# A change to a kernel

A Trainium2 kernel in Tile. Each change is traced through the code before it is run; then its result is given, and at the end why.

## The inputs

The reference program's inputs, by name, type and shape:

~~~text
x: float32 [8, 256, 512]
ctx_2048: float32 [8, 256, 512]
mask_1x1xSxS2_fc1: float32 [1, 1, 256, 256]
mask_Bx1xSxS2_ff1: float32 [8, 1, 256, 256]
L0_xattn_w_q: float32 [512, 512]
L0_xattn_w_k: float32 [512, 512]
L0_xattn_w_v: float32 [512, 512]
L0_xattn_w_o: float32 [512, 512]
L0_xattn_alpha: float32 []
L1_xattn_Wqkv0: float32 [3072, 256]
L1_xattn_Wqkv1: float32 [3072, 256]
L1_xattn_Winj0: float32 [3072, 256]
L1_xattn_Winj1: float32 [3072, 256]
L1_xattn_Wo: float32 [256, 1024]
L1_xattn_bo: float32 [256]
L1_xattn_r_w_bias: float32 [16, 64]
L2_xattn_ln1_s: float32 [512]
L2_xattn_ln1_b: float32 [512]
L2_xattn_w_qkv: float32 [512, 1536]
L2_xattn_b_qkv: float32 [1536]
L2_xattn_w_ao: float32 [512, 512]
L2_xattn_b_ao: float32 [512]
L2_xattn_ln2_s: float32 [512]
L2_xattn_ln2_b: float32 [512]
L2_xattn_w_q: float32 [512, 512]
L2_xattn_b_q: float32 [512]
L2_xattn_w_kv: float32 [512, 1024]
L2_xattn_b_kv: float32 [1024]
L2_xattn_w_co: float32 [512, 512]
L2_xattn_b_co: float32 [512]
L2_xattn_ln3_s: float32 [512]
L2_xattn_ln3_b: float32 [512]
L2_xattn_w1: float32 [512, 2048]
L2_xattn_b1: float32 [2048]
L2_xattn_w2: float32 [2048, 512]
L2_xattn_b2: float32 [512]
L3_xattn_ln1_w: float32 [512]
L3_xattn_ln1_b: float32 [512]
L3_xattn_ln2_w: float32 [512]
L3_xattn_ln2_b: float32 [512]
L3_xattn_maa_x: float32 [512]
L3_xattn_maa_w1: float32 [512, 160]
L3_xattn_maa_w2: float32 [5, 32, 512]
L3_xattn_maa_stack: float32 [1, 5, 512]
L3_xattn_time_decay: float32 [512]
L3_xattn_td_w1: float32 [512, 64]
L3_xattn_td_w2: float32 [64, 512]
L3_xattn_u: float32 [32, 16, 1]
L3_xattn_Wr: float32 [512, 512]
L3_xattn_Wk: float32 [512, 512]
L3_xattn_Wv: float32 [512, 512]
L3_xattn_Wg: float32 [512, 512]
L3_xattn_Wo: float32 [512, 512]
L3_xattn_gn_w: float32 [512]
L3_xattn_gn_b: float32 [512]
L3_xattn_ffn_maa_k: float32 [512]
L3_xattn_ffn_maa_r: float32 [512]
L3_xattn_Wfk: float32 [512, 512]
L3_xattn_Wfr: float32 [512, 512]
L3_xattn_Wfv: float32 [512, 512]
~~~

## The kernel

This version passes the check below. Parts that the changes do not touch are left out, as marked.

~~~python
import math
from contextlib import ExitStack
from functools import partial
from itertools import chain
import numpy as _np
import concourse.bass as bass
import concourse.tile as tile
from concourse import mybir
from concourse._compat import with_exitstack
from concourse.masks import make_identity
F32 = mybir.dt.float32
F32R = mybir.dt.float32r
# ... lines 13 to 19 left out
H = 512
class K:
# ... lines 22 to 25 left out
    def hi(self, eng, dst, src):
# ... lines 27 to 29 left out
        elif eng == "v":
# ... lines 31 to 33 left out
    def lo(self, eng, dst, src, hi):
        nc = self.nc
        e = nc.vector if eng == "v" else nc.gpsimd
        e.tensor_tensor(dst, src, hi.bitcast(F32), ALU.subtract)
    def split(self, hi, lo, src, e1="a", e2="v"):
        self.hi(e1, hi, src)
        self.lo(e2, lo, src, hi)
# ... lines 41 to 46 left out
def layer0(k, B, ident, xn, xT, cT, wq, wk, wv, woT, alpha, zout):
    tc, nc = k.tc, k.nc
    scale = 1.0 / math.sqrt(H)
    with ExitStack() as ctx:
        wp = ctx.enter_context(tc.tile_pool(name="l0w", bufs=1, reuse_waits="tile"))
# ... lines 52 to 56 left out
        with tc.tile_pool(name="l0s", bufs=2, reuse_waits="tile") as sp:
            for (a, b, dh, dl) in ((wk, wq, MTh, MTl), (wv, woT, WVh, WVl)):
                hl = []
                for nm, src in (("a", a), ("b", b)):
                    f = sp.tile([P, 4, H], F32, tag="wf", name="wf")
                    nc.sync.dma_start(f, src.rearrange("(c p) h -> p c h", p=P))
                    h_ = sp.tile([P, 4, H], F32R, tag="wh" + nm, name="wh")
                    l_ = sp.tile([P, 4, H], F32R, tag="wl" + nm, name="wl")
                    for c in range(4):
                        k.split(h_[:, c], l_[:, c], f[:, c], "a", "v")
                    hl.append((h_, l_))
# ... lines 68 to 72 left out
        ip = ctx.enter_context(tc.tile_pool(name="l0i", bufs=2, reuse_waits="tile"))
        sp = ctx.enter_context(tc.tile_pool(name="l0t", bufs=2, reuse_waits="tile"))
        s2 = ctx.enter_context(tc.tile_pool(name="l0sm", bufs=3, reuse_waits="tile"))
        pp = ctx.enter_context(tc.tile_pool(name="l0p", bufs=2, space=PSUM, reuse_waits="tile"))
        for bp in range(B // 2):
            b0 = 2 * bp
            xc = {}
            for nm, src in (("c", cT), ("x", xT)):
# ... lines 81 to 83 left out
                h_ = ip.tile([P, 4, 2, SH], F32R, tag=nm + "h", name="inh")
                l_ = ip.tile([P, 4, 2, SH], F32R, tag=nm + "l", name="inl")
                for c in range(4):
                    k.split(h_[:, c], l_[:, c], f[:, c], "p", "p")
                xc[nm] = (h_, l_)
# ... lines 89 to 95 left out
            for bb in range(2):
# ... lines 97 to 103 left out
                S = pp.tile([P, 2, SH], F32, tag="S", name="S")
# ... lines 105 to 119 left out
                T = pp.tile([P, 2, SH], F32, tag="T", name="T")
                for st in range(2):
                    for it in range(2):
                        nc.tensor.transpose(T[:, st, it * P:it * P + P], Pm[:, it, st * P:st * P + P], ident)
                Th = s2.tile([P, 2, SH], F32R, name="Th"); Tl = s2.tile([P, 2, SH], F32R, name="Tl")
                k.split(Th, Tl, T)
# ... lines 126 to 134 left out
def layer1(k, B, ident, z, u, w, woT, bo, rwb, zout):
    tc, nc = k.tc, k.nc
    NP = 8
    NU = (B // 2) * NP
    ET = mybir.EngineType
    with ExitStack() as ctx:
# ... lines 141 to 179 left out
        def acts(bp, q):
            d = A[bp]
            f, c = d["f", q], q % 2
            h_ = zp.tile([P, 2, 512], F32R, tag=f"{q}h", name="zh")
            l_ = zp.tile([P, 2, 512], F32R, tag=f"{q}l", name="zl")
            k.split(h_, l_, f, "a", "v" if q % 2 or bp == 0 else "p")
            d[q] = h_, l_
# ... lines 187 to 200 left out
        def gemm(un, t, i, part):
# ... lines 202 to 215 left out
            if i == 0:
                if t == 0:
                    d["X1"], d["X2"] = xp.tile([P, 2, 2, 512], F32R, tag="X1", name="X1"), X2s[un % 2]
                elif t == 1:
# ... lines 220 to 232 left out
            def rest():
# ... lines 234 to 239 left out
                if i == 1:
                    a_, b_ = (d["X2"][0:64], d["X1"][0:64]) if t == 0 else (d["K1"][64:128], d["K1"][0:64])
                    for bb in range(2):
                        k.hi("p", a_[:, bb], b_[:, bb].bitcast(F32))
            posts.append((act, rest if t < 2 else None))
        def turn_v(un, bb):
# ... lines 246 to 250 left out
            posts.append((lambda: nc.scalar.copy(v, ps), None))
# ... lines 252 to 279 left out
        def pv(un, g):
# ... lines 281 to 292 left out
            elif j > 1:
                nc.vector.tensor_tensor(d["Q", bb], d["Q", bb], Pt, ALU.add)
            if j == 3:
                av = d["av", bb] = ap_.tile([P, 512], F32, tag="av", name="av", bufs=3)
                posts.append((lambda: nc.scalar.copy(av, pav), None))
# ... lines 298 to 303 left out
        def sums(un):
# ... lines 305 to 317 left out
            posts.append((spread, None))
# ... lines 319 to 353 left out
        def outproj(un, bb, ot):
# ... lines 355 to 359 left out
            posts.append((lambda: nc.vector.tensor_tensor(acc[:, ot, bb], acc[:, ot, bb], po, ALU.add), None))
        def centre(bp, bb):
# ... lines 362 to 374 left out
            posts.append((None, post))
        def variance(bp, bb):
# ... lines 377 to 383 left out
            posts.append((None, lambda: nc.vector.tensor_copy(d["va"][:, 4 * bb:4 * bb + 4], ps)))
# ... lines 385 to 393 left out
        def normed(bp, bb):
# ... lines 395 to 402 left out
            posts.append((None, post))
# ... lines 404 to 417 left out
        for un in range(-1, NU + 1):
            cur, nxt, prv = 0 <= un < NU, un + 1 < NU, un >= 1
            end, last = un == NU, un == NU - 1
            bp = (un - 2) // NP
            done = un >= 2 and (un - 2) % NP == NP - 1 and not end
            for s in range(16):
# ... lines 424 to 431 left out
                if prv and s == 0:
                    pv(un - 1, 7)
                    posts.pop()[0]()
# ... lines 435 to 459 left out
                if prv and not end:
# ... lines 461 to 465 left out
                    if s in (9, 12):
                        heads(un - 1, s // 12, "av" if last else "ap")
                    if s in (11, 12, 14, 15):
                        outproj(un - 1, s // 14, s % 2 if s > 12 else s - 11)
# ... lines 470 to 476 left out
                if un >= 3 and (un - 3) % NP == NP - 1 and not end and s < 5:
                    if s % 2:
                        spread_dev((un - 3) // NP, s // 2)
                    elif s:
                        normed((un - 3) // NP, s // 4)
                if un + 2 < NU:
                    if s in (4, 10, 14):
                        weights(un + 2, {4: 1, 10: 0, 14: 2}[s])
                    if s in (2, 7):
                        load_w(un + 2, s // 7 * 2)
                if un + 3 < NU and s == 12:
                    load_w(un + 3, 1)
                if cur and s == 3:
                    load_wo(un)
                if un + 2 < NU:
                    if (un + 2) % NP == 0:
                        b1 = (un + 2) // NP
                        if s in (5, 6):
                            raw(b1, s - 5)
                        if s >= 12:
                            acts(b1, s - 12)
                        if s in (12, 13):
                            raw(b1, s - 10)
                if last:
                    if s == 10:
                        sums_now(un, 0)
                    if s == 13:
                        sums_now2(un, 0)
                        wo_split(un)
                if end:
                    bp = NU // NP - 1
                    if s == 0:
                        sums_now(un - 1, 1)
                        heads(un - 1, 0, "av")
                        outproj(un - 1, 0, 0)
                        outproj(un - 1, 0, 1)
                    if s == 1:
                        sums_now2(un - 1, 1)
                        heads(un - 1, 1, "av")
                        centre(bp, 0)
                        outproj(un - 1, 1, 0)
                        outproj(un - 1, 1, 1)
                    if s == 2:
                        variance(bp, 0)
                    if s == 3:
                        centre(bp, 1)
                    if s == 4:
                        variance(bp, 1)
                    if s == 5:
                        deviation(bp)
                        for bb in range(2):
                            spread_dev(bp, bb)
                            normed(bp, bb)
def ln_rows(k, pool, dst, src, n):
    nc = k.nc
    mv = pool.tile([P, n, 2], F32, tag="mv", name="mv")
    for i in range(n):
        st = pool.tile([P, 6], F32, tag="st", name="st")
        nc.vector.bn_stats(st, src[i])
        nc.vector.bn_aggr(mv[:, i], st)
    sd = pool.tile([P, n], F32, tag="sd", name="sd")
    nc.scalar.activation(sd, mv[:, :, 1], AF.Sqrt, bias=k.eps)
    rd = pool.tile([P, n], F32, tag="rd", name="rd")
    nc.vector.reciprocal(rd, sd)
    for i in range(n):
        nc.vector.tensor_scalar(dst[i], src[i], mv[:, i, 0:1], rd[:, i:i + 1], ALU.subtract, ALU.mult)
def attention(k, B, ident, xin, xout, wq, wk, wv, wo, bq, bk, bv, bo, lns, lnb, mask, kvT):
    tc, nc = k.tc, k.nc
    HD = 32
    scale = 1.0 / math.sqrt(HD)
    self_kv = kvT is None
    NB = B // 2
    with ExitStack() as ctx:
        E = ctx.enter_context
        sp = E(tc.tile_pool(name="atp", bufs=4, reuse_waits="tile"))
        ip = E(tc.tile_pool(name="ati", bufs=1, reuse_waits="tile"))
        sm = E(tc.tile_pool(name="atm", bufs=4, reuse_waits="tile"))
        cp = E(tc.tile_pool(name="atc", bufs=1, reuse_waits="tile"))
        hl = E(tc.tile_pool(name="ath", bufs=1, reuse_waits="tile"))
        cp2 = E(tc.tile_pool(name="atd", bufs=1, reuse_waits="tile"))
        qp = E(tc.tile_pool(name="atq", bufs=2, reuse_waits="tile"))
        xp = E(tc.tile_pool(name="atx", bufs=2, reuse_waits="tile"))
        pg = E(tc.tile_pool(name="atg", bufs=2, space=PSUM, reuse_waits="tile"))
# ... lines 560 to 566 stand in the diff
            for bb in range(2):
                nc.sync.dma_start(xi[:, 2 * bb:2 * bb + 2], xin[2 * bp + bb].rearrange("(t p) e -> p t e", p=P))
        def load_mask(b):
            key = b if mask.shape[0] > 1 else 0
            if key not in masks:
                m = xp.tile([P, 2, SH], F32, tag="mk", name="mk", bufs=min(2, mask.shape[0]))
                nc.sync.dma_start(m, mask[key].rearrange("(t p) j -> p t j", p=P))
                masks[key] = [m]
            masks[b] = masks[key]
        def mask_term(b):
            if len(masks[b]) == 1:
                c = xp.tile([P, 2, SH], F32, tag="mc", name="mc", bufs=min(2, mask.shape[0]))
                nc.vector.tensor_scalar(c, masks[b][0], 1.0, 10000.0 / scale, ALU.subtract, ALU.mult)
                masks[b].append(c)
        load_in(0)
        def col(nm, a):
            t = ip.tile([P, 4], F32, name=nm)
            nc.sync.dma_start(t, a)
            return t
        s_, b_ = col("lns", lns), col("lnb", lnb)
        def pre(eng, ins):
            if eng in k.mark:
                tc.add_manual_dep(k.mark[eng], getattr(ins, "ins", ins).name, mybir.DependencyInfo(mybir.DependencyClass.NoSync, mybir.DependencyReason.DATA))
        def weight(nm, src, bias, normed):
            h_, l_ = W[nm] = [(cp2 if nm == "v" else cp).tile([P, 4, H], F32R, name="w" + nm + e) for e in "hl"]
            s3 = src.rearrange("(c p) n -> p c n", p=P)
            B_[nm] = col("b" + nm, bias)
            W["f", nm] = []
            for c0 in (0, 2):
                f = sp.tile([P, 2, H], F32, tag="T", name="wst")
                nc.sync.dma_start(f, s3[:, c0:c0 + 2])
                for c in (c0, c0 + 1):
                    x = f[:, c - c0]
                    W["f", nm].append(x)
                    if normed:
                        ins = nc.scalar.activation(h_[:, c], x, AF.Identity, scale=s_[:, c:c + 1])
                        low = nc.vector.scalar_tensor_tensor(l_[:, c], x, s_[:, c:c + 1], h_[:, c].bitcast(F32), ALU.mult, ALU.subtract)
                    else:
                        ins = nc.scalar.copy(h_[:, c], x)
                        k.lo("p", l_[:, c], x, h_[:, c])
                    if nm != "v":
                        pre("a", ins)
                        if normed:
                            pre("v", low)
        def lift(nm):
            ps = pg.tile([P, 4], F32, tag="g", name="lift")
            for t in range(4):
                for c in range(4):
                    nc.tensor.matmul(ps[:, t:t + 1], W["f", nm][c][:, t * P:t * P + P], b_[:, c:c + 1], start=(c == 0), stop=(c == 3))
            nc.vector.tensor_tensor(B_[nm], B_[nm], ps, ALU.add)
        W, B_ = {}, {}
        W = {}
        def stats(bp, tks):
            d = S[bp]
            if "mv" not in d:
                d["mv"] = sm.tile([P, 4, 2], F32, tag="mv", name="mv", bufs=2)
            for tk in tks:
                st = sm.tile([P, 6], F32, tag="st", name="st")
                for ins in (nc.vector.bn_stats(st, d["xi"][:, tk]), nc.vector.bn_aggr(d["mv"][:, tk], st)):
                    if bp == 0:
                        pre("v", ins)
        def deviation(bp):
            d = S[bp]
            d["sd"] = sm.tile([P, 4], F32, tag="sd", name="sd", bufs=2)
            ins = nc.scalar.activation(d["sd"], d["mv"][:, :, 1], AF.Sqrt, bias=k.eps)
            if bp == 0:
                pre("a2", ins)
        def norm(bp, tks):
            d = S[bp]
            if 0 in tks:
                d["rd"] = sm.tile([P, 4], F32, tag="rd", name="rd", bufs=2)
                nc.vector.reciprocal(d["rd"], d["sd"])
            rd = d["rd"]
            for tk in tks:
                x = d["xi"][:, tk]
                ins = nc.vector.tensor_scalar(x, x, d["mv"][:, tk, 0:1], rd[:, tk:tk + 1], ALU.subtract, ALU.mult)
                if bp == 0:
                    pre("v2", ins)
        def turn(bp, tk):
            d = S[bp]
            if tk == 0:
                d["x"] = [hl.tile([P, 4, 512], F32R, tag=n, name=n) for n in ("xh", "xl")]
                if self_kv:
                    d["kv"] = d["x"]
            ps = pg.tile([P, 4, P], F32, tag="g", name="g")
            sl = slice(tk * P, tk * P + P)
            h_, l_ = d["x"][0][:, :, sl], d["x"][1][:, :, sl]
            def pe():
                for c in range(4):
                    nc.tensor.transpose(ps[:, c], d["xi"][:, tk, c * P:c * P + P], ident)
            if tk % 2:
                L["pe"].append(pe)
# ... lines 659 to 665 stand in the diff
                    nc.tensor.matmul(ps, lh, rh, start=(i == 0), stop=False)
                    nc.tensor.matmul(ps, lh, rl, start=False, stop=False)
                    nc.tensor.matmul(ps, ll, rh, start=False, stop=(i == 3))
            some(0)
            L["pe"].append(lambda: some(2))
        def load_kv(bp, c):
            d = S[bp]
            if c == 0:
                d["kv"] = [xp.tile([P, 4, 2, SH], F32R, tag=n, name=n, bufs=1).rearrange("p c b s -> p c (b s)") for n in ("kh", "kl")]
            f = xp.tile([P, 2, SH], F32, tag="kf", name="kf")
            nc.sync.dma_start(f, kvT[2 * bp:2 * bp + 2, c * P:c * P + P].rearrange("b p s -> p b s"))
            L["pool"].append(lambda: k.split(d["kv"][0][:, c], d["kv"][1][:, c], f.rearrange("p b s -> p (b s)"), "p", "p"))
        def qk(bp, t, nm):
            d = S[bp]
            xh, xl = d["x"] if nm == "q" else d["kv"]
            os_ = slice(t * P, t * P + P)
            ps = pg.tile([P, 2, SH], F32, tag="g", name="g")
            halves(ps, [(W[nm][0][:, c, os_], W[nm][1][:, c, os_], xh[:, c], xl[:, c]) for c in range(4)])
            T = d[nm, t] = qp.tile([96, 4, 2, SH], F32R, tag=nm, name=nm)
            bias = B_[nm]
            r0 = 64 if nm == "q" else 32
            full = [xp.tile([P, 512], F32R, tag=e + "f", name="full") for e in "hl"]
            pv_ = ps.rearrange("p b s -> p (b s)")
            def low():
                nc.vector.scalar_tensor_tensor(full[1], pv_, bias[:, t:t + 1], full[0].bitcast(F32), ALU.add, ALU.subtract)
                for f, r in zip(full, (0, r0)):
                    for h in range(4):
                        nc.sync.dma_start(T[r:r + 32, h].rearrange("p b s -> p (b s)").bitcast(F32), f[32 * h:32 * h + 32].bitcast(F32))
# ... lines 694 to 700 stand in the diff
            ps = pg.tile([P, H], F32, tag="g", name="g")
            halves(ps, [(d["kv"][0][:, c, sl], d["kv"][1][:, c, sl], W["v"][0][:, c], W["v"][1][:, c]) for c in range(4)])
            V = d["v", tk] = xp.tile([P, H], F32, tag="V", name="V", bufs=6)
            L["act"].append(lambda: nc.scalar.copy(V, ps))
        def outproj(bp, tk):
            d = S[bp]
            b, r0 = 2 * bp + tk // 2, tk % 2 * P
            sl = slice(tk * P, tk * P + P)
            ps = pg.tile([P, H], F32, tag="g", name="g")
# ... lines 710 to 717 stand in the diff
                L["store"].append(lambda: nc.scalar.dma_start(xout[b, r0:r0 + P], xr))
            L["dve"].append(post)
        def load_xr(bp, tk):
            b, r0 = 2 * bp + tk // 2, tk % 2 * P
            xr = S[bp]["xr", tk] = xp.tile([P, H], F32, tag="xr", name="xr", bufs=2)
            nc.sync.dma_start(xr, xin[b, r0:r0 + P])
            L["pool"].append(lambda: nc.gpsimd.tensor_tensor(xr, xr, bot, ALU.add))
        def scores(u):
            bp, t, bb, hp = u
            d = S[bp]
            ps = d["S", u] = p_s.tile([P, 2, 2, SH], F32, tag="S", name="S")
            for h2 in range(2):
                for it in range(2):
                    h = 2 * hp + h2
                    nc.tensor.matmul(ps[:, h2, it], d["q", t][:, h, bb, it * P:it * P + P], d["k", t][:, h, bb], start=True, stop=True)
        def soft(u):
            bp, t, bb, hp = u
            d = S[bp]
            m, c = masks[2 * bp + bb]
            T = d["T", u] = sp.tile([P, 2, 2, SH], F32, tag="T", name="T")
            nc.vector.tensor_tensor(T, d["S", u], m.unsqueeze(1).broadcast_to((P, 2, 2, SH)), ALU.mult)
            mx = sm.tile([P, 4], F32, tag="mx", name="mx")
            for i in range(4):
                sl = T[:, i // 2, i % 2]
                nc.vector.tensor_tensor_reduce(sl, sl, c[:, i % 2], 1.0, -3.0e38, ALU.add, ALU.max, mx[:, i:i + 1])
            nb = d["nb", u] = sm.tile([P, 4], F32, tag="nb", name="nb")
            nc.vector.tensor_scalar(nb, mx, -scale, None, ALU.mult)
        def expo(u, rows):
            d = S[u[0]]
            if 0 in rows:
                d["sums", u] = sm.tile([P, 4], F32, tag="sums", name="sums")
            for i in rows:
                sl = d["T", u][:, i // 2, i % 2]
                nc.scalar.activation(sl, sl, AF.Exp, bias=d["nb", u][:, i:i + 1], scale=scale, accum_out=d["sums", u][:, i:i + 1])
        def scale_p(u):
            d = S[u[0]]
            r = sm.tile([P, 4], F32, tag="r", name="r")
            nc.vector.reciprocal(r, d["sums", u])
            for i in range(4):
                sl = d["T", u][:, i // 2, i % 2]
                nc.gpsimd.tensor_scalar(sl, sl, r[:, i:i + 1], 1.0, ALU.mult, ALU.mult)
        def flip(u, h2):
            d = S[u[0]]
            Tp = p_a.tile([P, 2, SH], F32, tag="T", name="Tp")
            for jt in range(2):
                for it in range(2):
                    nc.tensor.transpose(Tp[:, jt, it * P:it * P + P], d["T", u][:, h2, it, jt * P:jt * P + P], ident)
            d["PT", u, h2] = xp.tile([P, 2, SH], F32, tag="PT", name="PT", bufs=5)
            return lambda: nc.scalar.copy(d["PT", u, h2], Tp)
        def pv(u):
            bp, t, bb, hp = u
            if hp == 0:
                return None
            d = S[bp]
            if bb == 0:
                d["av", t] = xp.tile([P, 512], F32, tag="av", name="av", bufs=6)
            pa = p_a.tile([P, SH], F32, tag="av", name="pa")
            for jt in range(2):
                for h in range(4):
                    o = t * P + 32 * h
                    nc.tensor.matmul(pa[32 * h:32 * h + 32], d["v", 2 * bb + jt][:, o:o + 32], d["PT", (bp, t, bb, h // 2), h % 2][:, jt],
                                     start=(jt == 0), stop=(jt == 1), tile_position=(0, 32 * h))
            return lambda: nc.scalar.activation(d["av", t][:, bb * SH:bb * SH + SH], pa, AF.Identity, bias=B_["v"][:, t:t + 1])
        unit = lambda n: (n // 16, n % 16 // 4, n % 4 // 2, n % 2)
        NS = 16 * NB
        pv_copy, dev = None, []
        for n in range(-13, NS + 9):
            if n == -4:
                ET = mybir.EngineType
                E(tc.manual_schedule(engines={ET.PE, ET.DVE, ET.Pool, ET.Activation, ET.SP}))
            pool, L["pool"], store, L["store"] = L["pool"], [], L["store"], []
            if 3 <= n < NS + 3:
                scale_p(unit(n - 3))
            if 4 <= n < NS + 4:
                flip(unit(n - 4), 0)()
            if pv_copy:
                pv_copy()
# ... lines 795 to 801 stand in the diff
                last = bp == NB - 1
                first = bp == 0
                if r == -19:
                    load_in(bp)
                if r == -13 and first:
                    weight("q", wq, bq, True)
                    weight("k", wk, bk, self_kv)
                    for nm in "qk" if self_kv else "q":
                        lift(nm)
                st = (-12, -11) if first else (-15, -14)
                if r in st:
                    stats(bp, (0, 1) if r == st[0] else (2, 3))
                if r == st[1]:
                    dev.append(bp)
                st = (-10, -9, -8, -7) if first else (-13, -11, -9, -7)
                if r in st:
                    norm(bp, (st.index(r),))
                if r == -6 and first:
                    weight("v", wv, bv, self_kv)
                    if self_kv:
                        lift("v")
                    W["o"] = cp2.tile([P, 4, H], F32, name="wot")
                    nc.sync.dma_start(W["o"], wo.rearrange("(c p) n -> p c n", p=P))
                    bot = cp2.tile([P, H], F32, name="bot")
                    nc.sync.dma_start(bot, bo.broadcast_to((P, H)))
                if r in (-1, 1):
                    load_mask(2 * bp + (r + 1) // 2)
                if r in (0, 2):
                    mask_term(2 * bp + r // 2)
                if r in (-6, -5):
                    if not self_kv:
                        load_kv(bp, 2 * r + 12)
                        load_kv(bp, 2 * r + 13)
                    turn(bp, 2 * r + 12)
                    turn(bp, 2 * r + 13)
                if r in (-4, -1, 3, 7):
                    qk(bp, (r + 5) // 4, "q")
                if r in (-3, 1, 5, 9):
# ... lines 840 to 846 stand in the diff
                    outproj(bp, o.index(r))
# ... lines 848 to 868 stand in the diff
def mlp(k, B, ident, xin, xout, w1, b1, w2, b2, lns, lnb):
    tc, nc = k.tc, k.nc
    NB = B // 2
    with ExitStack() as ctx:
        E = ctx.enter_context
        cp = E(tc.tile_pool(name="mlc", bufs=1, reuse_waits="tile"))
        st = E(tc.tile_pool(name="mlst", bufs=3, reuse_waits="tile"))
        xp = E(tc.tile_pool(name="mlx", bufs=1, reuse_waits="tile"))
        sm = E(tc.tile_pool(name="mlm", bufs=4, reuse_waits="tile"))
        hp = E(tc.tile_pool(name="mlh", bufs=3, reuse_waits="tile"))
        pg = E(tc.tile_pool(name="mlg", bufs=4, space=PSUM, reuse_waits="tile"))
        p_o = E(tc.tile_pool(name="mlo", bufs=1, space=PSUM, reuse_waits="tile"))
        rows = lambda x, bp: x[2 * bp:2 * bp + 2].rearrange("b (t p) e -> p (b t) e", p=P)
        X, W1, W2, q_ = {}, {}, {}, []
        def load(dst, src):
            if q_:
                with tc.issue_after(q_[-1]):
                    ins = nc.sync.dma_start(dst, src)
            else:
                ins = nc.sync.dma_start(dst, src)
            q_.append(getattr(ins, "ins", ins))
        def load_in(bp):
            X["xi"] = xp.tile([P, 4, H], F32, tag="xi", name="xi")
            load(X["xi"], rows(xin, bp))
        def normed(bp):
            ln_rows(k, sm, [X["xi"][:, tk] for tk in range(4)], [X["xi"][:, tk] for tk in range(4)], 4)
        def turn(bp, tk):
            if tk == 0:
                X[bp] = [xp.tile([P, 4, 512], F32R, tag=n, name=n, bufs=2) for n in ("xh", "xl")]
            ps = pg.tile([P, 4, P], F32, tag="g", name="g")
            for c in range(4):
                nc.tensor.transpose(ps[:, c], X["xi"][:, tk, c * P:c * P + P], ident)
            xa = hp.tile([P, 4, P], F32, tag="gl", name="xa", bufs=2)
            for c in range(4):
                nc.scalar.activation(xa[:, c], ps[:, c], AF.Identity, bias=b_[:, c:c + 1], scale=s_[:, c:c + 1])
            k.split(X[bp][0][:, :, tk * P:tk * P + P], X[bp][1][:, :, tk * P:tk * P + P], xa, "p", "v")
        load_in(0)
        s_ = cp.tile([P, 4], F32, name="s_")
        load(s_, lns)
        b_ = cp.tile([P, 4], F32, name="b_")
        load(b_, lnb)
        b1t = cp.tile([P, 16], F32, name="b1t")
        load(b1t, b1)
        def weight1(q):
            W1[q] = [cp.tile([P, 4, 512], F32R, name=f"w1{e}{q}") for e in "hl"]
            for c0 in (0, 2):
                f = st.tile([P, 2, 512], F32, tag="w", name="wst")
                load(f, w1.rearrange("(c p) n -> p c n", p=P)[:, c0:c0 + 2, q * 512:q * 512 + 512])
                for c in (c0, c0 + 1):
                    k.split(W1[q][0][:, c], W1[q][1][:, c], f[:, c - c0], "a", "v")
        def weight2(f0):
            W2[f0] = [cp.tile([P, 2, H], F32R, name=f"w2{e}{f0}") for e in "hl"]
            f = st.tile([P, 2, 512], F32, tag="w", name="wst")
            load(f, w2.rearrange("(c p) n -> p c n", p=P)[:, 2 * f0:2 * f0 + 2])
            for c in range(2):
                k.split(W2[f0][0][:, c], W2[f0][1][:, c], f[:, c], "a", "p")
        weight1(0)
        normed(0)
        for tk in range(4):
            turn(0, tk)
        b2t = cp.tile([P, H], F32, name="b2t")
        load(b2t, b2.broadcast_to((P, H)))
        for bp in range(NB):
            xh, xl = X[bp]
            po = [p_o.tile([P, H], F32, tag=f"o{tk}", name="po") for tk in range(4)]
            def second(f, hh, hl):
                wh, wl = (w[:, f % 2] for w in W2[f // 2])
                for tk in range(4):
                    sl = slice(tk * P, tk * P + P)
                    for q, (a, b) in enumerate(((hh, wh), (hh, wl), (hl, wh))):
                        nc.tensor.matmul(po[tk], a[:, sl], b, start=(f == 0 and q == 0), stop=(f == 15 and q == 2))
            prev = []
            for f in range(16):
                ps = pg.tile([P, 512], F32, tag="g", name="g")
                fs = slice(f % 4 * P, f % 4 * P + P)
                wh, wl = W1[f // 4]
                k.mm3(ps, [(wh[:, c, fs], wl[:, c, fs], xh[:, c], xl[:, c]) for c in range(4)])
                g = hp.tile([P, 512], F32, tag="gl", name="gl", bufs=2)
                nc.scalar.activation(g, ps, AF.Gelu_apprx_tanh, bias=b1t[:, f:f + 1])
                hh = hp.tile([P, 512], F32R, tag="hh", name="hh")
                hl = hp.tile([P, 512], F32R, tag="hl", name="hl")
                k.split(hh, hl, g, "v", "v")
                prev.append((f, hh, hl))
# ... lines 952 to 955 left out
                if len(prev) > 2:
                    second(*prev.pop(0))
                if bp + 1 < NB:
                    if f == 1:
                        load_in(bp + 1)
                    elif f == 4:
                        normed(bp + 1)
                    elif f in (9, 10, 11, 12):
# ... lines 964 to 980 left out
def layer3a(k, B, ident, xin, gout, oout, st0, s0, w):
    tc, nc = k.tc, k.nc
    with ExitStack() as ctx:
        E = ctx.enter_context
        cp = E(tc.tile_pool(name="tmc", bufs=1, reuse_waits="tile"))
        pg = E(tc.tile_pool(name="tmg", bufs=5, space=PSUM, reuse_waits="tile"))
        def const(nm, a):
            t = cp.tile(list(a.shape), F32, name=nm)
# ... lines 989 to 991 left out
        ap_ = E(tc.tile_pool(name="tma", bufs=2, reuse_waits="tile"))
# ... lines 993 to 1021 left out
        def mix(b, j):
            q, r0 = divmod(32 * j, P)
            rs = slice(r0, r0 + 32)
            (xxh, xxl), out = S[b]["xx"], []
            for c2 in range(2):
                ps = pg.tile([P, 2, SH], F32, tag="g", name="g")
                for e in range(2):
                    cs = slice((2 * c2 + e) * P, (2 * c2 + e) * P + P)
                    for i, (a, b_) in enumerate(((m2h, xxh), (m2h, xxl), (m2l, xxh))):
                        nc.tensor.matmul(ps[:, e], a[rs, q, cs], b_[rs, q], start=(i == 0), stop=(i == 2), tile_position=(r0, 0))
                out.append(ps)
# ... lines 1033 to 1036 left out
                nc.vector.scalar_tensor_tensor(x[:, c], d["ps", j][c // 2][:, c % 2], ms[:, j, c:c + 1], d["sx"][:, c], ALU.add, ALU.mult)
# ... lines 1038 to 1049 left out
        def keep(b, nm, n, j, c2):
            if c2 == 0:
                S[b][nm] = ap_.tile([P, 4, SH], F32, tag=nm, name=nm)
            nc.scalar.copy(S[b][nm][:, 2 * c2:2 * c2 + 2], project(b, n, j, c2))
        def proj(b, r):
# ... lines 1055 to 1059 left out
            elif r == -5:
                xi = d["xi"]
                ln_rows(k, sm, [xi[:, it] for it in range(2)], [xi[:, it] for it in range(2)], 2)
            elif r == -4:
# ... lines 1064 to 1071 left out
            elif r == -3:
# ... lines 1073 to 1080 left out
                for q, (o0, n) in enumerate(((0, 128), (128, 32))):
# ... lines 1082 to 1086 left out
                    d["xt"].append(t)
            elif r == -2:
# ... lines 1089 to 1094 left out
            elif r == -1:
                mixed(b, 2)
            elif r == 0:
                keep(b, "v", "Wv", 2, 0)
                mix(b, 0)
            elif r == 1:
# ... lines 1101 to 1103 left out
                later.append((d["vv"].rearrange("(c p) t -> p c t", p=P), d["v"]))
            elif r == 2:
                keep(b, "k", "Wk", 0, 0)
                mix(b, 3)
            elif r == 3:
# ... lines 1109 to 1111 left out
            elif r == 4:
# ... lines 1113 to 1115 left out
            elif r == 5:
# ... lines 1117 to 1123 left out
            elif r == 6:
# ... lines 1125 to 1134 left out
            if r in (6, 7):
# ... lines 1136 to 1138 left out
                if r == 7:
                    later.append((gout[b].rearrange("(c p) t -> p c t", p=P), d["g"]))
# ... lines 1141 to 1183 left out
        def store(b, c):
# ... lines 1185 to 1188 left out
                S[b]["on"] = xp.tile([P, 2, H], F32, tag="xi", name="on")
# ... lines 1190 to 1192 left out
            if c == 3:
                later.append((oout[b].rearrange("(t p) e -> p t e", p=P), on))
        unit = lambda n: (n // 8, n % 8 // 2, n % 2)
        E(tc.manual_schedule(engines={mybir.EngineType.Pool, mybir.EngineType.DVE, mybir.EngineType.PE}))
        NS = 8 * B
        for n in range(-14, NS + 3):
            if -4 <= n < NS - 4 and n % 2 == 0:
                load_A(*unit(n + 4)[:2])
            if -2 <= n < NS - 2:
                kv(*unit(n + 2))
            while later:
                nc.gpsimd.dma_start(*later.pop(0))
            if 0 < n <= NS:
                reduce(*unit(n - 1))
            if 1 < n <= NS + 1 and n % 2 == 1:
                store(*unit(n - 2)[:2])
            if -1 <= n < NS - 1 and n % 2 == 1:
                bonus(*unit(n + 1)[:2])
# ... lines 1211 to 1214 left out
            if 0 <= n < NS:
                scan(*unit(n))
def layer3b(k, B, ident, xin, gin, oin, xout, st0, w):
    tc, nc = k.tc, k.nc
    NB = B // 2
    with ExitStack() as ctx:
# ... lines 1221 to 1229 left out
        S = {}
# ... lines 1231 to 1240 left out
        for tk in range(2):
            load(0, tk)
        def const(nm, a):
            t = cp.tile(list(a.shape), F32, name=nm)
# ... lines 1245 to 1251 left out
        def weight(n):
            h_ = wp.tile([P, 4, H], F32R, name=n + "h")
            l_ = wp.tile([P, 4, H], F32R, name=n + "l")
            for c0 in (0, 2):
                f = xp.tile([P, 2, H], F32, tag="wst", name="wst")
                nc.sync.dma_start(f, rows(n)[:, c0:c0 + 2])
                for c in range(2):
                    k.split(h_[:, c0 + c], l_[:, c0 + c], f[:, c], "a", "p")
                yield
            WR[n] = h_, l_
# ... lines 1262 to 1360 left out
        for bp in range(NB):
# ... lines 1362 to 1366 left out
def tile_kernel(ctx, tc, *aps):
    a = dict(zip(_ORDER, aps))
    B = 8
    nc = tc.nc
    k = K(tc)
    cp = ctx.enter_context(tc.tile_pool(name="const", bufs=1))
# ... lines 1373 to 1392 left out
def _layouts(i):
# ... lines 1394 to 1398 left out
    cols = lambda v: v.reshape(-1, P).T
    row = lambda v: v.reshape(1, -1)
    x, c = g["x"], g["ctx_2048"]
    B = x.shape[0]
    w1 = _np.stack([_np.stack([l1(f"{n}{h}") for n in ("Wqkv", "Winj")]) for h in range(2)])
    w1 = w1.reshape(2, 2, 3, 8, P, 2, P).transpose(3, 6, 2, 0, 1, 5, 4)
    d = {
        "x": x, "ctx": c, "xT": x.transpose(0, 2, 1), "cT": c.transpose(0, 2, 1),
        "l0_wq": l0("w_q"), "l0_wk": l0("w_k"), "l0_wv": l0("w_v"), "l0_woT": l0("w_o").T, "l0_alpha": l0("alpha").reshape(1, 1),
        "l1_w": w1, "l1_woT": l1("Wo").T.reshape(8, P, SH).transpose(1, 0, 2), "l1_bo": l1("bo").reshape(2, P).T, "l1_rwb": l1("r_w_bias").reshape(8, P).T,
# ... lines 1409 to 1420 left out
    for n in ("Wr", "Wk", "Wv", "Wg", "Wo", "Wfk", "Wfr", "Wfv"):
        d[n] = l3(n).T
# ... lines 1423 to 1433 left out
def kernel(**inputs):
# ... lines 1435 to 1440 left out
    _ORDER.clear()
    for name, v in _layouts(inputs).items():
        v = _np.ascontiguousarray(v)
        arrays[f"in_{name}_dram"] = v
        _ORDER.append(name)
        args.append(nc.dram_tensor(f"in_{name}_dram", v.shape, _mybir.dt.from_np(v.dtype), kind="ExternalInput").ap())
    _ORDER.append("out")
    args.append(nc.dram_tensor("out_0_dram", (8, SH, H), F32, kind="ExternalOutput").ap())
# ... lines 1449 to 1452 left out
~~~

## The check

Each version is built for the chip and then run in the instruction-level simulator with its race detector on. The run must end, and the outputs must be finite and agree with the reference within bounds. A version can fail by a data race, a semaphore race, a deadlock, NaN or inf, wrong values, a read of memory that it has not written, or a refusal by the build. The simulator fills memory that was never written with NaN and refuses most reads of bytes that still belong to an earlier tile. Tile gives a tile its slot at its first write; tiles of one tag take their slots in the order in which the code first writes them, while other ready work may be reordered; a deadlock over slots is found when the kernel is built. The race detector takes semaphore waits and drains, with what follows from them, as order. Queue order serves between TensorE's matmuls and transposes, except in the row-tile case below; on another engine it does not order a compute instruction's write after an earlier compute instruction's read, whatever the distance. It also counts as data races, when nothing orders them, two engines on one PSUM bank and 32-partition quadrant, reads included; two matmuls from different row tiles of one tiling mode into one bank and quadrant; and two Pool instructions in which different Q7 cores both read or both write the same 16 partitions, the cores being counted from each operand's start partition. A wait on an engine's compute instruction covers its earlier compute instructions. Most reads of SBUF or PSUM bytes last written under another tensor's name are refused, padding included.

## Change 1, to the kernel above

~~~diff
--- before.py
+++ after.py
@@ -560,7 +560,8 @@
         p_s = E(tc.tile_pool(name="ats", bufs=2, space=PSUM, reuse_waits="tile"))
         p_a = E(tc.tile_pool(name="ata", bufs=1, space=PSUM, reuse_waits="tile"))
         S, masks = {}, {}
-        L = {n: [] for n in ("early", "act", "low", "dve", "pool", "store", "pe")}
+        L = {n: [] for n in ("pe", "pe2", "early", "act", "dve", "pool", "store")}
+        dups = [[], [], [], []]
         def load_in(bp):
             d = S[bp] = {}
             xi = d["xi"] = ip.tile([P, 4, H], F32, tag="xi", name="xi")
@@ -659,7 +660,7 @@
             else:
                 pe()
             L["early"].append(lambda: k.hi("a", h_, ps))
-            L["low"].append(lambda: k.lo("v", l_, ps, h_))
+            L["dve"].append(lambda: k.lo("v", l_, ps, h_))
         def halves(ps, terms):
             def some(i0):
                 for i, (lh, ll, rh, rl) in list(enumerate(terms))[i0:i0 + 2]:
@@ -694,7 +695,7 @@
             L["act"].append(lambda: nc.scalar.activation(full[0], pv_, AF.Identity, bias=bias[:, t:t + 1]))
             L["dve"].append(low)
             for h in (0, 2):
-                L["pool"].append(partial(k.hi, "p", T[96 - r0:128 - r0, h:h + 2], T[0:32, h:h + 2].bitcast(F32)))
+                dups[-1].append(partial(k.hi, "p", T[96 - r0:128 - r0, h:h + 2], T[0:32, h:h + 2].bitcast(F32)))
         def value(bp, tk):
             d = S[bp]
             sl = slice(tk * P, tk * P + P)
@@ -710,8 +711,11 @@
             def pe(c0):
                 for c in (c0, c0 + 1):
                     nc.tensor.matmul(ps, d["av", c][:, sl], W["o"][:, c], start=(c == 0), stop=(c == 3))
-            pe(0)
-            L["pe"].append(lambda: pe(2))
+            if tk > 1:
+                L["pe2"] += [lambda: pe(0), lambda: pe(2)]
+            else:
+                pe(0)
+                L["pe"].append(lambda: pe(2))
             xr = d["xr", tk]
             def post():
                 nc.vector.tensor_tensor(xr, xr, ps, ALU.add)
@@ -795,7 +799,8 @@
                 pv_copy = None
             for f in store:
                 f()
-            for f in pool:
+            dups.append([])
+            for f in dups.pop(0) + pool:
                 f()
             for bp in range(NB):
                 r = n - 16 * bp
@@ -840,7 +845,7 @@
                     qk(bp, (r + 3) // 4, "k")
                 if r in (-2, 0, 2, 4):
                     value(bp, r // 2 + 1)
-                o = (20, 21, 22, 23) if last else (20, 22, 24, 27)
+                o = (20, 21, 22, 23) if last else (22, 24, 26, 27)
                 if r + 2 in o:
                     load_xr(bp, o.index(r + 2))
                 if r in o:
@@ -848,21 +853,27 @@
             if 5 <= n < NS + 5:
                 pv_copy = pv(unit(n - 5))
             flip1 = flip(unit(n - 4), 1) if 4 <= n < NS + 4 else None
-            for f in L["pe"] + L["early"]:
+            for f in L["pe"]:
                 f()
             if 0 <= n < NS:
                 scores(unit(n))
+            for f in L["pe2"]:
+                f()
             if 2 <= n < NS + 2:
-                expo(unit(n - 2), range(4))
+                expo(unit(n - 2), (0, 1))
             if flip1:
                 flip1()
-            for f in L["act"] + L["low"]:
+            for f in L["early"]:
+                f()
+            if 2 <= n < NS + 2:
+                expo(unit(n - 2), (2, 3))
+            for f in L["act"]:
                 f()
             if 1 <= n < NS + 1:
                 soft(unit(n - 1))
             for f in L["dve"]:
                 f()
-            for nm in ("pe", "early", "act", "low", "dve"):
+            for nm in ("pe", "pe2", "early", "act", "dve"):
                 L[nm].clear()
             if dev:
                 deviation(dev.pop())
~~~

### Trace

1. The hunks, in order.
- Hunk 1: `L` loses "low" and gains "pe2". A new `dups` starts with four empty lists.
- Hunk 2 (`turn`): the low split moves from `L["low"]` to `L["dve"]`. It reads PSUM tag "g" and writes `xl`.
- Hunk 3 (`qk`): the Pool copies inside `T` (tags "q" and "k", 96 partitions) move from `L["pool"]` to `dups[-1]`.
- Hunk 4 (`outproj`): for `tk > 1` both matmul halves go to `L["pe2"]`. PSUM tag "g".
- Hunk 5: each trip appends a list to `dups` and runs the popped one before `pool`.
- Hunk 6: the `outproj` trips of a pair that is not last become 22, 24, 26, 27. `load_xr` runs two trips earlier, so it moves too.
- Hunk 7: `early` runs after `scores`, the first half of `expo` and `flip1`. `pe2` runs after `scores`. `expo` is split into rows (0, 1) and (2, 3). The clear list has the new names.

2. Delay of `dups`. At trip n the append makes five lists and the pop leaves four, with the list of n at index 3. It sits at index 2 after n+1, 1 after n+2 and 0 after n+3, and it is popped at n+4. The old path swapped `L["pool"]` once per trip, so it ran at n+1. The delay goes from 1 to 4.

3. Are the copies in time for q? `qk(bp, (r + 5) // 4, "q")` at r = -4, -1, 3, 7 gives t = 0, 1, 2, 3, so the copies run at 0, 3, 7, 11. `scores` first reads t at r = 0, 4, 8, 12. At r = 0 the `dups.pop(0)` loop stands above `scores(unit(n))`. All four q tiles are in time.

4. Are they in time for k? `qk(bp, (r + 3) // 4, "k")` at r = -3, 1, 5, 9 gives copies at 1, 5, 9, 13, while the first reads are at 0, 4, 8, 12. With `r0 = 32` the low DMA fills rows 32:64, the high DMA fills 0:32, and the copy fills 64:96. The matmul takes `d["k", t][:, h, bb]`, all 96 partitions. At n = 0 rows 64:96 of k tile 0 have no write under that name ahead of the read in the code. No dependency can order a read after a write that is traced later. That is a read of unwritten or foreign bytes, and it is met once the simulator runs. The remaining question is whether the build gets that far.

5. PSUM tag "g": `pg` has `bufs=2`, and `turn`, `qk`, `value` and `outproj` all use that tag. B = 8, so NB = 4. Trip n = 26 is the first with a deferred `outproj`. For bp = 0, r = 26 and `o.index(26)` is 2, so tk = 2. For bp = 1, r = 10, which is in none of the printed trips for `qk`, `value`, `turn` or `outproj`. For bp = 2, r = -6, so `turn(2, 0)` and `turn(2, 1)` run. bp = 3 has r = -22, which matches no printed trip. Three "g" tiles are created: C for `outproj(0, 2)`, A for turn 0 and Bt for turn 1.

6. Order of first writes at n = 26.
- `outproj(0, 2)` traces no matmul, because `L["pe2"] += [lambda: pe(0), lambda: pe(2)]`.
- `turn(2, 0)` has an even tk, so `pe()` writes A at once.
- `turn(2, 1)` puts its `pe` in `L["pe"]`, and the first flush writes Bt.
- `scores(unit(26))` follows, then `pe2` writes C.
Slots go out in the order A, Bt, C. With two slots, C needs A or Bt to be released.

7. What releases A or Bt? Each is read by `k.hi("a", h_, ps)` on ScalarE and by `k.lo("v", l_, ps, h_)` on VectorE. The high reads are flushed from `early`. They follow `expo(unit(24), (0, 1))` and `flip1()`, whose transposes into `Tp` precede C on the PE, so they do not need C. The low reads now sit in `L["dve"]`.

8. Order inside `L["dve"]`. The loop takes `for bp in range(NB)` upwards. bp = 0 appends `post` of `outproj(0, 2)` first; bp = 2 then appends low A and low Bt. The list is [post C, low A, low Bt]. `post` is `nc.vector.tensor_tensor(xr, xr, ps, ALU.add)` on C and needs the four matmuls of both `pe` halves.

9. Can VectorE or the PE take the later work first? At n = -4 the code enters `tc.manual_schedule(engines={ET.PE, ET.DVE, ET.Pool, ET.Activation, ET.SP})`, which lists both engines, so their instructions keep the code's order. The circle is:
- the first matmul of C waits for a slot of A or Bt;
- either slot waits for its low read on VectorE;
- both low reads stand behind post C on VectorE;
- post C waits for the matmuls of C.
No member can start. `pg` has no other slot for that tag, and any slots left from n = 25 go to A and Bt before C.

10. Would the old text form this circle? It drained `L["low"]` ahead of `L["dve"]`, and `pe(0)` ran at once. At its r = 27, C was written first, A second, and Bt waited for a slot. High A and low A came ahead of post C and needed only A, so A was released. Moving `lo` into "dve" and moving C behind both turns together close the circle. n = 27 has the same shape: `outproj(0, 3)` with turns 2 and 3 of pair 2.

11. Could the last pair avoid it? It uses 20 to 23, which for NB = 4 are n = 68 to 71, where no later pair turns. That does not help n = 26.

12. Other places.
- Splitting `expo` keeps one `sums` tile: the creation is under `if 0 in rows`, and the second call reuses `d["sums", u]`. This closes.
- `xr` keeps two buffers. tk 0 to 3 load at 20, 22, 24, 25 and are added at 22, 24, 26, 27, so at most two are live. This closes as well.
- `early` now follows `scores`, but nothing in `scores(unit(n))` reads the `xh`/`xl` written in that trip. `qk` first runs at r = -4, after the turns at -6 and -5.

13. Weighing. Two faults are certain. The k copies come one trip late, and the simulator would refuse or poison that read. The slot circle at n = 26 is in the instruction order itself, and slot deadlocks are found when the kernel is built, before any simulated read. The deadlock is therefore expected first, with the unwritten k rows behind it.

Verdict before the run: it deadlocks (chance of passing: 2 in 100).

### Result

The version deadlocked.

~~~text
DeadlockException: Deadlock detected!
Tile g_15348 (needed by I-15382, InstMatmult from kernel.py::713) is waiting for a slot of tag 'g' (without tag= or offset=, a tile's tag is its name) of pool 'atg' (bufs=2); all of that tag's slots are held by g_15351, g_15356.
If the tiles on a line above must be live at the same time, raise bufs= for their tag or give some of them another tag.
  line 1460, in kernel: with _tile.TileContext(nc) as tc:
~~~

## Trying a fix

Steps 6 to 9 hold: g_15348, wanted by I-15382 at line 713, is C, and g_15351 and g_15356 are A and Bt in the two slots of `atg`. The low reads must precede `post`. Step 4's k fault also needs mending: its copies must run within three trips, while four suit q.

~~~diff
--- before.py
+++ after.py
@@ -661,5 +661,5 @@
                 pe()
             L["early"].append(lambda: k.hi("a", h_, ps))
-            L["dve"].append(lambda: k.lo("v", l_, ps, h_))
+            L["dve"].insert(0, lambda: k.lo("v", l_, ps, h_))
         def halves(ps, terms):
             def some(i0):
@@ -696,5 +696,5 @@
             L["dve"].append(low)
             for h in (0, 2):
-                dups[-1].append(partial(k.hi, "p", T[96 - r0:128 - r0, h:h + 2], T[0:32, h:h + 2].bitcast(F32)))
+                dups[-1 if nm == "q" else -2].append(partial(k.hi, "p", T[96 - r0:128 - r0, h:h + 2], T[0:32, h:h + 2].bitcast(F32)))
         def value(bp, tk):
             d = S[bp]
~~~

Both low reads now precede post C on VectorE and need only A, Bt and their high halves, so C gets a slot; n = 27, 42 and 43 follow suit. Reversing the two lows is harmless, since both tiles already hold slots. The k copies run at r = 0, 4, 8, 12, above `scores`. The `av` tag reaches exactly its six buffers at r = 26. A further fault hidden by the build failure is the main risk. Chance of passing: 88 in 100.

The patched version passed the check.

The run confirms that the build finds slots for every tile and that the simulated outputs hold; the patched version was not run on a chip. The patch cures both faults for the check and keeps `pe2`, the split `expo` and the long delay for q. It gives up one trip of delay for the k copies and puts the low reads of `turn` at the head of "dve". The two edits passed together, so neither was tested alone. The try asked for more than was needed: C needs one slot, so it is enough that one of the two low reads precedes `post`. The sixth `av` tile is created at r = 26, but its first write, and so its slot, comes with `pv_copy` at r = 27.

## Why change 1 failed

The deciding rule is that a tile which needs a slot waits for the last reader of a tile holding one, and on an engine under `manual_schedule` that reader cannot pass an instruction placed before it. Before the change `L["low"]` was flushed ahead of `L["dve"]`, and `pe(0)` ran at once. For the k rows the rule is that a read depends only on writes traced before it; the old delay of one trip kept those copies in time.

On a chip. The build stops while the instructions are being ordered, so no program exists and nothing reaches a chip.

The trace in hindsight. The forecast of a deadlock was right. Steps 5 to 9 decided it: the slot order at n = 26, the position of `post` ahead of both low reads, and the manual schedule that fixes both queues.

The result confirms the deadlock and that the build meets it first. The late k copies of step 4 were never simulated in the failing version, so that fault rests on the count. The patched version does not have them: index -2 of `dups` gives a delay of 3, so the copies come at r = 0, 4, 8, 12, above `scores` in the same trip. The pass agrees with what steps 3 and 12 closed.

To carry over. When a change defers the matmuls of one tile behind other tiles of the same tag in a manually scheduled trip, list the first writes against `bufs` and then check that the reads which free as many slots as the deferred tiles need do not stand behind a deferred tile's own reader on the same engine. When a delay list changes length, recount its delay against the first read of each tile.
